# A change to a kernel

A Trainium2 kernel in raw Bass. Each change is traced through the code before it is run; then its result is given, and at the end why.

## The inputs

The reference program's inputs, by name, type and shape:

~~~text
x: float32 [8, 256, 128]
ctx_1024: float32 [8, 256, 128]
g_xattn: float32 [2]
g_ffn: float32 [2]
L0_xattn_Wq: float32 [128, 128]
L0_xattn_Wk: float32 [128, 128]
L0_xattn_Wv: float32 [128, 128]
L0_xattn_lambda_q1: float32 [4]
L0_xattn_lambda_q2: float32 [4]
L0_xattn_lambda_k1: float32 [4]
L0_xattn_lambda_k2: float32 [4]
L0_ffn_gate_w: float32 [128, 8]
L0_ffn_gate_b: float32 [8]
L0_ffn_w1: float32 [8, 128, 512]
L0_ffn_b1: float32 [8, 512]
L0_ffn_w2: float32 [8, 512, 128]
L0_ffn_b2: float32 [8, 128]
L1_xattn_ln_l_w: float32 [128]
L1_xattn_ln_l_b: float32 [128]
L1_xattn_ln_c_w: float32 [128]
L1_xattn_ln_c_b: float32 [128]
L1_xattn_Wq: float32 [128, 1024]
L1_xattn_Wkv: float32 [128, 2048]
L1_xattn_Wo: float32 [1024, 128]
L1_xattn_bo: float32 [128]
L1_ffn_W_lin: float32 [128, 128]
L1_ffn_b_lin: float32 [128]
L1_ffn_gate_w: float32 [8, 128]
L1_ffn_left: float32 [8, 128, 4]
L1_ffn_right: float32 [8, 4, 128]
~~~

## The kernel

This version passes the check below. Parts that the changes do not touch are left out, as marked.

~~~python
from contextlib import ExitStack
from math import exp
import concourse.bass as bass
from concourse import mybir
F32 = mybir.dt.float32
BF16 = mybir.dt.bfloat16
F16 = mybir.dt.float16
F32R = mybir.dt.float32r
ALU = mybir.AluOpType
ACT = mybir.ActivationFunctionType
AX = mybir.AxisListType
P = 128
BATCH, SEQ, DIM = 8, 256, 128
TILES = BATCH * SEQ // P
TPB = SEQ // P
BANK = 512
TPK = BANK // P
CHUNKS = TILES // TPK
EPS = 1e-5
SUBW, HEADS_A, HEADW_A = 4, 16, 8
ROWT, GROUPS = 4, 8
Q_PARTS = (0, 0, 0, 1, 1, 2)
K_PARTS = (0, 1, 2, 0, 1, 0)
PAIRS = len(Q_PARTS)
KROWS = PAIRS * SUBW
MROWS = 2
SLOTS = 3
VPARTS = 3
VCOLS = VPARTS * HEADW_A + 1
LAMBDA_INIT = 0.8
SCALE_A = SUBW ** -0.5
PRING = 8
LAG = 5
A_TILES = ROWT * GROUPS
B_TILES = 2 * GROUPS
QUARTER = 4
HALF = GROUPS // 2
LOADS = 2 * ROWT + 1
COMBINE_LINKS = 7
COMBINE_AT = 8
EXPERTS, CAP, FF = 8, 80, 512
FCH = FF // P
EROWS = EXPERTS * CAP
ECH = EROWS // P
EHALF = EROWS // 2
def lo_on_vector(b, k):
    if isinstance(b, int) and b == BATCH - 1:
        return k % 2 == 1
    return k % 4 == 3
LO_V = sum(lo_on_vector(0, t) for t in range(B_TILES))
LO_G = B_TILES - LO_V
WIDE, HEADS_B, HEADW_B = 1024, 16, 64
PAIRS_B = HEADS_B // 2
SCALE_B = HEADW_B ** -0.5
CLIP = 11.0
RING_B = 4
LAG_B = 2
HEADC_B = HEADW_B + 1
VMID_B, VLOW_B = HEADC_B, HEADC_B + HEADW_B
VCOLS_B = VLOW_B + HEADW_B
AHEAD_B = 2
JOBS_V = 4
V_AT = 2
RING_QK = 4
JOBS_FIRST = [("qk", 0)] + [("v", j) for j in range(JOBS_V)] + [("qk", 1)]
def jobs_with(m, last):
    jobs = [] if last and m + AHEAD_B >= PAIRS_B else [("qk", (m + AHEAD_B) % PAIRS_B, (m + AHEAD_B) // PAIRS_B)]
    if not last and 0 <= m - V_AT < JOBS_V:
        jobs.append(("v", m - V_AT, 1))
    return jobs
JOBS_B = sum(len(jobs_with(m, False)) for m in range(PAIRS_B))
assert JOBS_B % 2 == 0 and len(JOBS_FIRST) % 2 == 0
def job_count(b, m, last=False):
    return b * JOBS_B + (len(JOBS_FIRST) + sum(len(jobs_with(i, last)) for i in range(m)))
def jobs_for_pair(b, m, last=False):
    if m >= AHEAD_B:
        return job_count(b, m - AHEAD_B, last) + 1
    if isinstance(b, int) and b == 0:
        return JOBS_FIRST.index(("qk", m)) + 1
    return job_count(b - 1, PAIRS_B - AHEAD_B + m) + 1
RANK = 4
ER = EXPERTS * RANK
class Chain:
    def __init__(self, eng, sem):
        self.eng, self.sem, self.n, self.base = eng, sem, 0, 0
    def mark(self, ins):
        ins.then_inc(self.sem, 1)
        self.n += 1
    def follow(self):
        self.eng.wait_ge(self.sem, self.base + self.n)
    def link(self, ins):
        self.mark(ins)
        self.follow()
def batches(eng, step, chain=None, links=0):
    step(0, 0, 0, True, False)
    turns = (BATCH - 2) // SLOTS
    with eng.Fori(0, turns) as i:
        if chain:
            start, chain.base = chain.n, i * (SLOTS * links)
        for j in range(1, SLOTS + 1):
            step(i * SLOTS + j, j % SLOTS, i + j // SLOTS, False, False)
    if chain:
        assert chain.n - start == SLOTS * links
        chain.n, chain.base = start + turns * SLOTS * links, 0
    step(BATCH - 1, (BATCH - 1) % SLOTS, (BATCH - 1) // SLOTS, False, True)
def batch_pairs(eng, step, chain=None, links=0):
    step(0, 0, True, False)
    turns = (BATCH - 2) // 2
    with eng.Fori(0, turns) as i:
        if chain:
            start, chain.base = chain.n, i * (2 * links)
        for j in (1, 2):
            step(i * 2 + j, j % 2, False, False)
    if chain:
        assert chain.n - start == 2 * links
        chain.n, chain.base = start + turns * 2 * links, 0
    step(BATCH - 1, (BATCH - 1) % 2, False, True)
def build(nc, I, out):
    with ExitStack() as ctx:
        def sb(name, shape, dt=F32, scope=ctx):
            return scope.enter_context(nc.sbuf_tensor(name, shape, dt))
        def sem(name):
            return ctx.enter_context(nc.semaphore(name))
        ps = ctx.enter_context(nc.psum_tensor("ps", [P, 8, BANK], F32))
        BANK_A, BANK_B, BANK_O, BANK_M = (0, 1), (2, 4), 6, 7
        ident = sb("ident", [P, P])
        identb = sb("identb", [P, P], BF16)
        x = sb("x", [P, TILES, DIM])
        cx = sb("cx", [P, TILES, DIM])
        eps = sb("eps", [P, 2])
        stat = sb("stat", [P, TILES, 6])
        mv = sb("mv", [P, TILES, 2])
        std = sb("std", [P, TILES])
        rstd = sb("rstd", [P, TILES])
        cT = sb("cT", [P, TILES, P])
        w3 = sb("w3", [P, 3, DIM])
        w3T = sb("w3T", [P, 3, DIM])
        lam_in = sb("lam_in", [P, 4, SUBW])
# ... lines 139 to 148 left out
        lnf = sb("lnf", [P, 4])
# ... lines 150 to 162 left out
        before = sb("before", [P, P], BF16)
# ... lines 164 to 200 left out
        prior = sb("prior", [P, EXPERTS, TILES], BF16, ffn0)
# ... lines 202 to 219 left out
        xn2 = sb("xn2", [P, TILES, DIM], F32, attn1)
        latT = sb("latT", [P, TILES, P], F32, attn1)
        tok_b = [sb(f"tok_b{i}", [P, 2, SEQ], F32, attn1) for i in range(2)]
        tok_parts = [[sb(f"tok_parts{i}_{p}", [P, 2, SEQ], F32R, attn1) for p in range(2)] for i in range(2)]
# ... lines 224 to 237 left out
        xn3 = sb("xn3", [P, TILES, DIM], F32, ffn1)
# ... lines 239 to 249 left out
        qk_dram = nc.dram_tensor("qk_dram", [2, ROWT, (KROWS + MROWS) * GROUPS, TILES * P], BF16).ap()
# ... lines 251 to 254 left out
        var_ready, std_ready, xn_ready = sem("var_ready"), sem("std_ready"), sem("xn_ready")
# ... lines 256 to 266 left out
        pv_done, o_saved = sem("pv_done"), sem("o_saved")
        m_split, m_turned, m_copied = sem("m_split"), sem("m_turned"), sem("m_copied")
        ld_ffn, ld_experts = sem("ld_ffn"), sem("ld_experts")
        x1_ready, xn1_split = sem("x1_ready"), sem("xn1_split")
        ffn_consts = sem("ffn_consts")
        bT_full, bT_out = sem("bT_full"), sem("bT_out")
        xT_full, xT_out = sem("xT_full"), sem("xT_out")
# ... lines 274 to 279 left out
        y_full, y_biased, yrow_full, yrow_out, y_split = sem("y_full"), sem("y_biased"), sem("yrow_full"), sem("yrow_out"), sem("y_split")
        moe_full, moe_used = sem("moe_full"), sem("moe_used")
        ld_l1 = sem("ld_l1")
        ones1_ready = sem("ones1_ready")
        ctxT_full, ctxT_out = sem("ctxT_full"), sem("ctxT_out")
        batch_loaded = [sem(f"batch_loaded{i}") for i in range(2)]
        weights_split, tok_high, tok_split = sem("weights_split"), sem("tok_high"), sem("tok_split")
# ... lines 287 to 299 left out
        JOBS = [("w", 0)] + [(what, c) for c in range(CHUNKS) for what in ("cT", "xT", "q", "k", "v")]
        job_at = {job: n for n, job in enumerate(JOBS)}
        def hi_of(k):
            return pexp[k % PRING][:].bitcast(BF16).rearrange("p r n (t two) -> p r n t two", two=2)[:, :, :, :, 1]
        def clip_hi_of(m):
            return pclip[m % RING_B][:].bitcast(BF16).rearrange("p n r (t two) -> p n r t two", two=2)[:, :, :, :, 1]
        def proj_bank(n):
            return ps[:, (5, 7)[n % 2], :]
        def qk_pieces(n, pair):
            bank, slot = proj_bank(n), pair % RING_QK
            rows = [slice(HEADW_B * r, HEADW_B * (r + 1)) for r in range(2)]
            return [([q[rows[r], r, :] for q in q_parts[slot]], bank[rows[r], 0:SEQ]) for r in range(2)] + \
                   [([k[:] for k in k_parts[slot]], bank[:, SEQ:2 * SEQ])]
        def v_piece(par, j, at):
            t, half = divmod(j, 2)
            return v1[par][:, t, 8 * half:8 * half + 8, at:at + HEADW_B]
        def by_head(bank):
            return bank.rearrange("p (h d) -> p h d", d=HEADW_B)
        def head_bank(k):
            return BANK_B[k % 2]
        @block.sync
        def _(sp):
# ... lines 322 to 324 left out
            for k, n in enumerate(("Wq", "Wk", "Wv")):
                sp.dma_start(w3[:, k, :], I["L0_xattn_" + n]).then_inc(ld_w, 16)
            sp.dma_start(cx[:], tok(I["ctx_1024"])).then_inc(ld_c, 16)
            for k, n in enumerate(("lambda_q1", "lambda_k1", "lambda_q2", "lambda_k2")):
                sp.dma_start(lam_in[:, k, :], I["L0_xattn_" + n].partition_broadcast(P)).then_inc(ld_small, 16)
# ... lines 330 to 348 left out
            def store_fill(c, stored):
                for side in range(2):
                    sp.dma_start(qk_dram[side, :, KROWS * GROUPS:, BANK * c:BANK * c + BANK], mfill[:, side, :]).then_inc(stored, 16)
            store_fill(0, qk_first)
            def store_parts(cols, done, stored):
                for side, which in enumerate((Q_PARTS, K_PARTS)):
                    sp.wait_ge(qk_split, 2 * done - 1 + side)
                    for pair, part in enumerate(which):
                        rows = slice(pair * SUBW * GROUPS, (pair + 1) * SUBW * GROUPS)
                        sp.dma_start(qk_dram[side, :, rows, cols], parts[:, side, part, cols]).then_inc(stored, 16)
# ... lines 359 to 361 left out
            def load_batch(b, s):
                for r in range(ROWT):
                    row = P // ROWT * r
                    for side, dst in enumerate((qaug[s][row:row + KROWS + MROWS, :, :],
                                                kaug[s][row:row + KROWS + MROWS, :, r, :])):
                        sp.dma_start(dst, qk_dram[side, r, :, bass.ds(b * SEQ, SEQ)].rearrange(
                            "(c g) t -> c g t", g=GROUPS)).then_inc(aug_loaded[s], 16)
                sp.dma_start(vbuf[s][:], vp[:, bass.ds(b * TPB, TPB), :, :]).then_inc(aug_loaded[s], 16)
            def m_rows(b, s, half):
                sp.wait_ge(m_copied, b * 2 + half + 1)
                for r in range(ROWT):
                    row = P // ROWT * r + KROWS
                    sp.dma_start(qaug[s][row:row + MROWS, HALF * half:HALF * half + HALF, :],
                                 mT[half][r * MROWS * HALF:(r + 1) * MROWS * HALF, :]).then_inc(m_loaded[s][half], 16)
# ... lines 376 to 389 left out
            with sp.Fori(0, (BATCH - 2) // SLOTS) as i:
                for j in range(1, SLOTS + 1):
                    b = i * SLOTS + j
                    m_rows(b, j % SLOTS, 1)
                    sp.wait_ge(pv_done, b * B_TILES)
                    load_batch(b + 2 if j < SLOTS else i * 2 + 5, (j + 2) % SLOTS)
                    m_rows(b + 1, (j + 1) % SLOTS, 0)
# ... lines 397 to 399 left out
            sp.dma_start(w2[:], I["L0_ffn_w2"].rearrange("e (c f) d -> f (e c) d", f=P)).then_inc(ld_experts, 16)
            def load_tokens(b, par):
                for side, src in enumerate((latT, cT)):
                    sp.dma_start(tok_b[par][:, side, :].rearrange("p (t n) -> p t n", n=P),
                                 src[:, bass.ds(b * TPB, TPB), :]).then_inc(batch_loaded[par], 16)
            sp.wait_ge(ctxT_out, CHUNKS)
            sp.wait_ge(xT_out, 2 * CHUNKS)
            load_tokens(0, 0)
            load_tokens(1, 1)
            with sp.Fori(0, (BATCH - 2) // 2) as i:
                for j in range(2):
                    sp.wait_ge(tok_split, i * 2 + (j + 1))
                    load_tokens(i * 2 + (j + 2), j)
            for c in range(CHUNKS):
# ... lines 414 to 416 left out
        @block.gpsimd
        def _(pool):
            c = Chain(pool, pool_self)
            c.link(nc.gpsimd.memset(ident[:], 0.0))
            c.link(nc.gpsimd.affine_select(out=ident[:], in_=ident[:], compare_op=ALU.not_equal, fill=1.0, base=0,
                                           pattern=[[-1, P]], channel_multiplier=1))
            nc.gpsimd.tensor_copy(identb[:], ident[:]).then_inc(consts_ready, 1)
            c.link(nc.gpsimd.memset(mfill[:, 0, :], 0.0))
            nc.gpsimd.memset(mfill[:, 1, :], 1.0).then_inc(fill_ready, 1)
# ... lines 426 to 430 left out
            for n in range(CHUNKS):
                pool.wait_ge(job_out, job_at[("v", n)] + 1)
                tiles = slice(TPK * n, TPK * n + TPK)
                heads = lambda ap: ap[:, tiles, :].rearrange("p t (h w) -> p (t h) w", w=HEADW_A)
# ... lines 435 to 437 left out
                c.link(nc.gpsimd.tensor_copy(vpart[1], heads(vres)))
                nc.gpsimd.tensor_tensor(vpart[2], heads(vres), vpart[1], ALU.subtract).then_inc(v_split, 1)
            nc.gpsimd.iota(iota_e[:], [[0, TILES], [1, EXPERTS]], base=0, channel_multiplier=0, allow_small_or_imprecise_dtypes=True)
            nc.gpsimd.iota(place0[:], [[CAP, EXPERTS], [0, TILES]], base=0, channel_multiplier=0, allow_small_or_imprecise_dtypes=True)
# ... lines 442 to 449 left out
            def step(b, s, turn, first, last):
                for k in range(B_TILES):
                    if not lo_on_vector(b, k):
                        pool.wait_ge(exp_done, b * B_TILES + k + 1)
                        nc.gpsimd.tensor_tensor(plo[k % PRING][:], pexp[k % PRING][:], hi_of(k), ALU.subtract).then_inc(lo_pool, 1)
# ... lines 455 to 471 left out
            def split_v(b, par, j):
                pool.wait_ge(v1_mid, b * JOBS_V + (j + 1))
                nc.gpsimd.tensor_tensor(v_piece(par, j, VLOW_B), by_head(v1res[j % 2][:]), v_piece(par, j, VMID_B),
                                        ALU.subtract).then_inc(v1_split, 1)
            for j in range(JOBS_V):
                split_v(0, 0, j)
            def step(b, par, first, last):
                for m in range(PAIRS_B):
                    pool.wait_ge(s_clip, b * PAIRS_B + (m + 1))
                    nc.gpsimd.tensor_tensor(pclo[m % RING_B][:], pclip[m % RING_B][:], clip_hi_of(m), ALU.subtract).then_inc(s_low, 1)
                    for what, j, ahead in jobs_with(m, last):
                        if what == "v":
                            split_v(b + ahead, 1 - par, j)
            batch_pairs(pool, step)
            pool.wait_ge(out_used, BATCH)
            nc.gpsimd.memset(twT[ER:ER + 1, :], 1.0).then_inc(twT_ones, 1)
            pool.wait_ge(xn_ready, CHUNKS * 5)
            pool.wait_ge(twT_ones, 1)
            for n in range(CHUNKS):
                pool.wait_ge(base_out, n + 1)
                tiles = slice(TPK * n, TPK * n + TPK)
                nc.gpsimd.tensor_tensor(x[:, tiles, :], x[:, tiles, :], base[:, tiles, :], ALU.add).then_inc(base_added, 1)
        @block.tensor
        def _(pe):
# ... lines 496 to 523 left out
            def score_a(b, s, a):
                g, r = a // ROWT, a % ROWT
                if not (isinstance(b, int) and b * A_TILES + a < 2):
                    pe.wait_ge(a_used, b * A_TILES + (a - 1))
                for t in range(TPB):
                    mm = nc.tensor.matmul(ps[:, BANK_A[a % 2], SEQ * t:SEQ * t + SEQ],
                                          qaug[s][:, g, P * t:P * t + P], kaug[s][:, g, r, :],
                                          start=True, stop=True)
                mm.then_inc(a_full, 1)
            def turn_max(b, half):
                pe.wait_ge(m_split, b * 2 + half + 1)
                if not (isinstance(b, int) and b * 2 + half < 1):
                    pe.wait_ge(m_copied, b * 2 + half)
                for t in range(TPB):
                    mm = nc.tensor.transpose(
                        ps[0:ROWT * MROWS * HALF, BANK_M, 0:SEQ // 2].bitcast(BF16)[:, P * t:P * t + P],
                        mpart[half][:, t, :, :, :], identb[:])
                mm.then_inc(m_turned, 1)
# ... lines 542 to 579 left out
            def turn_x(src, n):
                for i in range(CHUNKS):
                    pe.wait_ge(xn_ready, CHUNKS * n + i + 1)
                    for t in range(TPK):
                        mm = nc.tensor.transpose(ps[:, i, P * t:P * t + P], src[:, TPK * i + t, :], ident[:])
                    mm.then_inc(xT_full, 1)
# ... lines 586 to 614 left out
            nc.tensor.transpose(ps[:, 4, EXPERTS * FCH:EXPERTS * FCH + EXPERTS], b2_in[:],
                                ident[0:EXPERTS, 0:EXPERTS]).then_inc(bT_full, 1)
            turn_x(xn1, 1)
            pe.wait_ge(xT_out, CHUNKS)
            for t in range(TILES):
                mm = nc.tensor.matmul(ps[:, 5, EXPERTS * t:EXPERTS * t + EXPERTS], xT1[:, t, :], gate_w[:], start=True, stop=True)
            mm.then_inc(logits_full, 1)
            for i in range(CHUNKS):
                pe.wait_ge(xn_ready, CHUNKS * 2 + i + 1)
                for t in range(TPK):
                    mm = nc.tensor.transpose(ps[:, i, P * t:P * t + P], cx[:, TPK * i + t, :], ident[:])
                mm.then_inc(ctxT_full, 1)
            pe.wait_ge(mask_ready, 1)
            pe.wait_ge(ffn_consts, 1)
            nc.tensor.matmul(ps[:, 6, 0:EXPERTS * TILES], before[:], mask[:], start=True, stop=False)
            nc.tensor.matmul(ps[:, 6, 0:EXPERTS * TILES], onesb[:], prior[:], start=False, stop=True).then_inc(rank_full, 1)
            pe.wait_ge(diag_ready, 1)
            pe.wait_ge(ctxT_out, CHUNKS)
            for n in range(CHUNKS):
                nc.tensor.matmul(ps[:, n, :], onesh[:], diag[:, TPK * n:TPK * n + TPK, :], start=True, stop=True).then_inc(row_full, 1)
            pe.wait_ge(xn1_split, 1)
            for t in range(TILES):
# ... lines 637 to 663 left out
            for j in range(ECH):
                mm = nc.tensor.transpose(ps[:, 4 + j // 4, P * (j % 4):P * (j % 4) + P], yT[:, P * j:P * j + P], ident[:])
            mm.then_inc(yrow_full, 1)
            pe.wait_ge(y_split, 1)
            pe.wait_ge(onehotT_ready, 1)
            for t in range(TILES):
                if t >= 4:
# ... lines 671 to 673 left out
                        mm = nc.tensor.matmul(ps[:, t % 4, 0:DIM], onehotT[:, j, P * t:P * t + P], ypart[:, part, j, :],
                                              start=j == 0 and part == 0, stop=j == ECH - 1 and part == 2)
                mm.then_inc(moe_full, 1)
            turn_x(xn2, 3)
            pe.wait_ge(ld_l1, 16 * 8)
            pe.wait_ge(xT_out, 2 * CHUNKS)
            pe.wait_ge(ctxT_out, CHUNKS)
            pe.wait_ge(ones1_ready, 1)
            def project(count, n, what, j, b, par):
# ... lines 683 to 698 left out
            def scores(b, m, last):
                pe.wait_ge(proj_used, jobs_for_pair(b, m, last))
                if not (isinstance(b, int) and b * PAIRS_B + m < 2):
                    pe.wait_ge(s_exp, b * PAIRS_B + (m - 1))
                slot = m % RING_QK
                for t in range(TPB):
                    for i, (a, c) in enumerate(((0, 0), (0, 1), (1, 0))):
                        mm = nc.tensor.matmul(ps[:, 2 * (m % 2) + t, :], k_parts[slot][a][:, P * t:P * t + P],
                                              q_parts[slot][c][:], start=i == 0, stop=i == 2)
                mm.then_inc(s_full, 1)
# ... lines 709 to 726 left out
            def turn_o(b, par, m):
                pe.wait_ge(o_norm, b * PAIRS_B + (m + 1))
                if not (isinstance(b, int) and b * PAIRS_B + m < 1):
                    pe.wait_ge(oT_out, b * PAIRS_B + m)
                if m == 0 and not (isinstance(b, int) and b == 0):
                    pe.wait_ge(out_used, b)
                for t in range(TPB):
                    mm = nc.tensor.transpose(ps[:, 6, P * t:P * t + P],
                                             on[m % 2][:, t, :, :].rearrange("p r d -> p (r d)"), ident[:])
                mm.then_inc(oT_full, 1)
            def output(b, par):
                pe.wait_ge(oT_out, (b + 1) * PAIRS_B)
                for t in range(TPB):
                    for m in range(PAIRS_B):
                        mm = nc.tensor.matmul(ps[:, 6, P * t:P * t + P], oT[par][:, m, P * t:P * t + P], wo1[:, m, :],
                                              start=m == 0, stop=m == PAIRS_B - 1)
                mm.then_inc(out_full, 1)
# ... lines 744 to 747 left out
            def earlier(do, b, par, m, lag, first):
                if m >= lag:
                    do(b, par, m - lag)
                elif not first:
                    do(b - 1, 1 - par, PAIRS_B - lag + m)
# ... lines 753 to 776 left out
            pe.wait_ge(out_used, BATCH)
            nc.tensor.transpose(ps[:, 4, 0:P], wl_in[:], ident[:])
            nc.tensor.transpose(ps[:, 4, P:P + EXPERTS], gw_in[:], ident[0:EXPERTS, 0:EXPERTS]).then_inc(w1T_full, 1)
            turn_x(xn3, 4)
            pe.wait_ge(w1T_out, 1)
            pe.wait_ge(xT_out, 3 * CHUNKS)
            for t in range(TILES):
                mm = nc.tensor.matmul(ps[:, 5 + t // 8, (EXPERTS + ER) * (t % 8):(EXPERTS + ER) * (t % 8 + 1)], xT3[:, t, :], gl[:],
# ... lines 785 to 797 left out
            for t in range(TILES):
# ... lines 799 to 801 left out
                bank = ps[:, 4 + t % 4, 0:DIM]
                nc.tensor.matmul(bank, twT[:, P * t:P * t + P], right_b[:], start=True, stop=True).then_inc(lin_full, 1)
        @block.scalar
        def _(act):
            c = Chain(act, act_self)
            def job(what, n):
                act.wait_ge(job_full, job_at[(what, n)] + 1)
                return ps[:, job_at[(what, n)] % 8, :]
            def root(n, twice=False):
                act.wait_ge(var_ready, n + 1)
                if twice:
                    root_of = nc.scalar.activation(std[:], mv[:, :, 1], ACT.Sqrt, bias=eps[:, 1:2], scale=1 + EPS)
                else:
                    root_of = nc.scalar.activation(std[:], mv[:, :, 1], ACT.Sqrt, bias=eps[:, 0:1])
                root_of.then_inc(std_ready, 1)
            root(0)
            src = job("w", 0)
            for k in range(2):
                nc.scalar.activation(w3T[:, k, :].rearrange("p (r d g) -> p r g d", r=ROWT, g=GROUPS),
                                     src[:, P * k:P * k + P].rearrange("p (r g d) -> p r g d", r=ROWT, g=GROUPS), ACT.Copy)
            nc.scalar.activation(w3T[:, 2, :], src[:, 2 * P:3 * P], ACT.Copy).then_inc(job_out, 1)
            for what, n in JOBS[1:]:
                tiles, cols = slice(TPK * n, TPK * n + TPK), slice(BANK * n, BANK * n + BANK)
                dst = {"xT": xT[:, tiles, :], "cT": cT[:, tiles, :], "v": v32[:, tiles, :],
                       "q": qk32[:, 0, cols], "k": qk32[:, 1, cols]}[what]
                nc.scalar.activation(dst, job(what, n), ACT.Copy).then_inc(job_out, 1)
            act.wait_ge(lam_sum, 1)
            nc.scalar.activation(tg[:], gates[:], ACT.Tanh)
            nc.scalar.activation(lam_e[:], lam_s[:], ACT.Exp).then_inc(lam_exp, 1)
            def copy_max(b, half):
                act.wait_ge(m_turned, b * 2 + half + 1)
                nc.scalar.activation(mT[half][:], ps[0:ROWT * MROWS * HALF, BANK_M, 0:SEQ // 2].bitcast(BF16), ACT.Copy).then_inc(m_copied, 1)
            def save_o(b, s, q):
                act.wait_ge(pv_done, b * B_TILES + (q + 1) * QUARTER)
                nc.scalar.activation(oraw[s][:, :, q, :],
                                     ps[:, BANK_O, 0:TPB * ROWT * 2 * VCOLS].rearrange("p (a c) -> p a c", c=2 * VCOLS),
                                     ACT.Copy).then_inc(o_saved, 1)
# ... lines 839 to 861 left out
            batches(act, step)
            save_o(BATCH - 1, (BATCH - 1) % SLOTS, 2)
            save_o(BATCH - 1, (BATCH - 1) % SLOTS, 3)
            act.wait_ge(bT_full, 1)
            nc.scalar.activation(b1T[:], ps[:, 4, 0:EXPERTS * FCH], ACT.Copy)
            nc.scalar.activation(b2T[:], ps[:, 4, EXPERTS * FCH:EXPERTS * FCH + EXPERTS], ACT.Copy).then_inc(bT_out, 1)
            root(1)
            for n in range(CHUNKS):
                act.wait_ge(xT_full, n + 1)
                nc.scalar.activation(xT1[:, TPK * n:TPK * n + TPK, :], ps[:, n, :], ACT.Copy).then_inc(xT_out, 1)
            root(2)
            act.wait_ge(logits_max, 1)
            nc.scalar.activation(lg[:], lg[:], ACT.Exp).then_inc(logits_exp, 1)
            act.wait_ge(ld_l1, 16 * 8)
            for n in range(CHUNKS):
                act.wait_ge(ctxT_full, n + 1)
                nc.scalar.activation(cT[:, TPK * n:TPK * n + TPK, :], ps[:, n, :], ACT.Identity,
                                     bias=lnf[:, 3:4], scale=lnf[:, 2:3]).then_inc(ctxT_out, 1)
            for n in range(CHUNKS):
                act.wait_ge(row_full, n + 1)
                nc.scalar.activation(place_row[:, BANK * n:BANK * n + BANK], ps[:, n, :], ACT.Copy).then_inc(row_out, 1)
            act.wait_ge(onehot_used, TILES)
            for half in range(2):
# ... lines 885 to 891 left out
            nc.scalar.activation(yrow[:, 0:4, :], ps[:, 4, :], ACT.Copy)
            nc.scalar.activation(yrow[:, 4:ECH, :], ps[:, 5, 0:P], ACT.Copy).then_inc(yrow_out, 1)
            act.wait_ge(ld_l1, 16 * 8)
            root(3, twice=True)
            for n in range(CHUNKS):
                act.wait_ge(xT_full, CHUNKS + n + 1)
                nc.scalar.activation(latT[:, TPK * n:TPK * n + TPK, :], ps[:, n, :], ACT.Identity,
                                     bias=lnf[:, 1:2], scale=lnf[:, 0:1]).then_inc(xT_out, 1)
            def split_tokens(b, par):
                act.wait_ge(batch_loaded[par], (b - par) * 16 + 32)
                nc.scalar.activation(tok_parts[par][0][:], tok_b[par][:], ACT.Copy).then_inc(tok_high, 1)
            def copy_proj(count, n, what, j, par):
                act.wait_ge(proj_full, count + 1)
                if what == "qk":
                    for dst, src in qk_pieces(n, j):
                        last = nc.scalar.activation(dst[0], src, ACT.Copy)
                else:
                    last = nc.scalar.activation(v_piece(par, j, 0), by_head(proj_bank(n)), ACT.Copy)
                last.then_inc(proj_high, 1)
            def copy_oT(b, par, m):
                act.wait_ge(oT_full, b * PAIRS_B + (m + 1))
                nc.scalar.activation(oT[par][:, m, :], ps[:, 6, 0:SEQ], ACT.Copy).then_inc(oT_out, 1)
            act.wait_ge(ones1_ready, 1)
            split_tokens(0, 0)
            for n, (what, j) in enumerate(JOBS_FIRST):
                copy_proj(n, n, what, j, 0)
            def step(b, par, first, last):
                n = 0
                for m in range(PAIRS_B):
# ... lines 921 to 923 left out
                    nc.scalar.activation(pclip[m % RING_B][:], ps[:, 2 * (m % 2):2 * (m % 2) + 2, :].rearrange("p n (r t) -> p n r t", r=2),
                                         ACT.Exp, scale=SCALE_B).then_inc(s_exp, 1)
                    if m == 1 and not last:
                        split_tokens(b + 1, 1 - par)
# ... lines 928 to 934 left out
            batch_pairs(act, step)
            for m in range(PAIRS_B - LAG_B - 1, PAIRS_B):
                copy_oT(BATCH - 1, (BATCH - 1) % 2, m)
            act.wait_ge(w1T_full, 1)
            nc.scalar.activation(wlT[:], ps[:, 4, 0:P], ACT.Copy)
            nc.scalar.activation(gl[:, 0:EXPERTS], ps[:, 4, P:P + EXPERTS], ACT.Copy).then_inc(w1T_out, 1)
            root(4)
            for n in range(CHUNKS):
                act.wait_ge(xT_full, 2 * CHUNKS + n + 1)
                nc.scalar.activation(xT3[:, TPK * n:TPK * n + TPK, :], ps[:, n, :], ACT.Copy).then_inc(xT_out, 1)
            for n in range(CHUNKS):
                act.wait_ge(base_full, n + 1)
                nc.scalar.activation(base[:, TPK * n:TPK * n + TPK, :], ps[:, n, :], ACT.Copy, scale=tg[:, 3:4]).then_inc(base_out, 1)
            act.wait_ge(sc_shifted, 1)
            nc.scalar.activation(sc[:], sc[:], ACT.Exp).then_inc(sc_exp, 1)
            for n in range(CHUNKS):
                act.wait_ge(twT_full, n + 1)
                nc.scalar.activation(twT[0:ER, BANK * n:BANK * n + BANK], ps[0:ER, n, :], ACT.Copy).then_inc(twT_out, 1)
        @block.vector
        def _(dve):
            c = Chain(dve, dve_self)
            nc.vector.memset(eps[:, 0:1], EPS)
            nc.vector.memset(eps[:, 1:2], EPS * EPS)
            def stats(src, tiles=range(TILES)):
                for t in tiles:
                    last = nc.vector.bn_stats(stat[:, t, :], src[:, t, :])
                return last
            def variances(last):
                c.link(last)
                for t in range(TILES):
                    last = nc.vector.bn_aggr(mv[:, t, :], stat[:, t, :])
                last.then_inc(var_ready, 1)
            def norm(n, src, dst):
                dve.wait_ge(std_ready, n + 1)
                c.link(nc.vector.reciprocal(rstd[:], std[:]))
                for t in range(TILES):
                    last = nc.vector.tensor_scalar(dst[:, t, :], src[:, t, :], mv[:, t, 0:1], rstd[:, t:t + 1], ALU.subtract, ALU.mult)
                    if t % TPK == TPK - 1:
                        last.then_inc(xn_ready, 1)
# ... lines 974 to 993 left out
            def max_a(b, a):
                g, r = a // ROWT, a % ROWT
                dve.wait_ge(a_full, b * A_TILES + (a + 1))
                nc.vector.tensor_reduce(nmax[g // HALF][:, :, r, g % HALF],
                                        ps[:, BANK_A[a % 2], :].rearrange("p (t n) -> p t n", t=TPB),
                                        AX.X, ALU.max, negate=True).then_inc(a_used, 1)
            def split_max(b, half):
                dve.wait_ge(a_used, b * A_TILES + (half + 1) * (A_TILES // 2))
                whole = nmax[half][:].rearrange("p t r g -> p (t r) g")
                part = mpart[half][:].rearrange("p t r m g -> p (t r) m g")
                c.link(nc.vector.tensor_copy(part[:, :, 0, :], whole))
                nc.vector.tensor_tensor(part[:, :, 1, :], whole, part[:, :, 0, :], ALU.subtract).then_inc(m_split, 1)
            def combine(b, s, n):
                raw = oraw[s][:].rearrange("p a q (two c) -> p (a q two) c", two=2)
                part = [raw[:, :, HEADW_A * i:HEADW_A * (i + 1)] for i in range(VPARTS)]
                o = ov[:].rearrange("p a two w -> p (a two) w")
                r = rs[:].rearrange("p a two -> p (a two)")
                xb = x[:, bass.ds(b * TPB, TPB), :].rearrange("p t (h w) -> p (t h) w", w=HEADW_A)
                if n == 0:
                    dve.wait_ge(o_saved, b * 4 + 4)
                c.follow()
                if n == 0:
                    c.mark(nc.vector.tensor_tensor(o, part[1], part[2], ALU.add))
                if n == 1:
                    c.mark(nc.vector.tensor_tensor(o, o, part[0], ALU.add))
                if n == 2:
                    c.mark(nc.vector.reciprocal(r, raw[:, :, VCOLS - 1]))
                if n == 3:
                    c.mark(nc.vector.tensor_tensor(rs[:], rs[:], coef[:].unsqueeze(1).broadcast_to([P, TPB * ROWT * 4, 2]), ALU.mult))
                if n == 4:
                    c.mark(nc.vector.tensor_tensor(o, o, r.unsqueeze(2).broadcast_to([P, TPB * ROWT * 8, HEADW_A]), ALU.mult))
                if n == 5:
                    c.mark(nc.vector.tensor_tensor(ov[:, :, 0, :], ov[:, :, 0, :], ov[:, :, 1, :], ALU.add))
                if n == 6:
                    c.mark(nc.vector.tensor_tensor(xb, xb, ov[:, :, 0, :], ALU.add))
# ... lines 1029 to 1033 left out
            def step(b, s, turn, first, last):
                for k in range(B_TILES):
# ... lines 1036 to 1042 left out
                    if lo_on_vector(b, k):
                        dve.wait_ge(exp_done, b * B_TILES + (k + 1))
                        nc.vector.tensor_tensor(plo[k % PRING][:], pexp[k % PRING][:], hi_of(k), ALU.subtract).then_inc(lo_dve, 1)
                    if 0 <= k - COMBINE_AT < COMBINE_LINKS and not first:
                        combine(b - 1, (s - 1) % SLOTS, k - COMBINE_AT)
                    if last and k < COMBINE_AT:
                        stats(x, range(TILES - 2 * TPB)[k::COMBINE_AT])
                    if last and k == B_TILES - 1:
                        c.follow()
                        stats(x, range(TILES - 2 * TPB, TILES - TPB))
            batches(dve, step, c, COMBINE_LINKS + 2)
            for n in range(COMBINE_LINKS):
                combine(BATCH - 1, (BATCH - 1) % SLOTS, n)
            dve.wait_ge(dve_self, c.n)
            dve.wait_ge(aug_loaded[2], 3 * 16 * LOADS)
            nc.vector.tensor_copy(lam[:], lam[:]).then_inc(x1_ready, 1)
            variances(stats(x, range(TILES - TPB, TILES)))
            norm(1, x, xn1)
            variances(stats(cx))
            norm(2, cx, cx)
            wide = [P, TILES, EXPERTS]
            over_e = lambda ap: ap.unsqueeze(2).broadcast_to(wide)
            dve.wait_ge(logits_full, 1)
# ... lines 1066 to 1068 left out
            c.link(nc.vector.tensor_reduce(t16[:], lg[:], AX.X, ALU.max))
            nc.vector.tensor_tensor(lg[:], lg[:], over_e(t16[:]), ALU.subtract).then_inc(logits_max, 1)
            dve.wait_ge(logits_exp, 1)
            c.link(nc.vector.tensor_reduce(t16[:], lg[:], AX.X, ALU.add))
# ... lines 1073 to 1090 left out
            nc.vector.tensor_tensor(diag[:], ident[:].unsqueeze(1).broadcast_to([P, TILES, P]),
                                    place[:].unsqueeze(2).broadcast_to([P, TILES, P]), ALU.mult).then_inc(diag_ready, 1)
            for t in range(TILES):
                if t >= 4:
# ... lines 1095 to 1103 left out
                dve.wait_ge(h_full, e + 1)
                nc.vector.tensor_tensor(hidden[:, FCH * e:FCH * e + FCH, :], ps[:, e % 4, 0:FCH * CAP].rearrange("p (f c) -> p f c", f=FCH),
                                        b1T[:, FCH * e:FCH * e + FCH].unsqueeze(2).broadcast_to([P, FCH, CAP]), ALU.add).then_inc(h_biased, 1)
            for half in range(2):
                dve.wait_ge(y_full, half + 1)
                nc.vector.tensor_tensor(yT[:, EHALF * half:EHALF * half + EHALF].rearrange("p (e c) -> p e c", c=CAP),
                                        ps[:, 6 + half, 0:EHALF].rearrange("p (e c) -> p e c", c=CAP),
                                        b2T[:, 4 * half:4 * half + 4].unsqueeze(2).broadcast_to([P, 4, CAP]), ALU.add).then_inc(y_biased, 1)
            dve.wait_ge(yrow_out, 1)
            c.link(nc.vector.tensor_copy(ypart[:, 0], yrow[:]))
            c.link(nc.vector.tensor_tensor(yres[:], yrow[:], ypart[:, 0], ALU.subtract))
            c.link(nc.vector.tensor_copy(ypart[:, 1], yres[:]))
            nc.vector.tensor_tensor(ypart[:, 2], yres[:], ypart[:, 1], ALU.subtract).then_inc(y_split, 1)
            for t in range(TILES + 1):
                if t < TILES:
                    dve.wait_ge(moe_full, t + 1)
                    nc.vector.scalar_tensor_tensor(x[:, t, :], ps[:, t % 4, 0:DIM], gprob[:, t:t + 1], x[:, t, :], ALU.mult, ALU.add).then_inc(moe_used, 1)
                if t > 0:
                    dve.wait_ge(moe_used, t)
                    last = nc.vector.bn_stats(stat[:, t - 1, :], x[:, t - 1, :])
            variances(last)
            norm(3, x, xn2)
            low, high = exp(-CLIP), exp(CLIP)
            def split_tokens(b, par):
                dve.wait_ge(tok_high, b + 1)
                nc.vector.tensor_tensor(tok_parts[par][1][:], tok_b[par][:], tok_parts[par][0][:], ALU.subtract).then_inc(tok_split, 1)
            def copy_proj(count, n, what, j, b, par):
                dve.wait_ge(proj_high, count + 1)
                if what == "qk":
                    for dst, src in qk_pieces(n, j):
                        last = nc.vector.tensor_tensor(dst[1], src, dst[0], ALU.subtract)
                    last.then_inc(proj_used, 1)
                    return
                if not (isinstance(b, int) and b * JOBS_V + j < 2):
                    dve.wait_ge(v1_split, b * JOBS_V + (j - 1))
                rest = by_head(v1res[j % 2][:])
                nc.vector.tensor_tensor(rest, by_head(proj_bank(n)), v_piece(par, j, 0), ALU.subtract).then_inc(proj_used, 1)
                dve.wait_ge(proj_used, count + 1)
                nc.vector.tensor_copy(v_piece(par, j, VMID_B), rest).then_inc(v1_mid, 1)
            def norm_o(b, m):
                dve.wait_ge(o_full, b * PAIRS_B + (m + 1))
                src = ps[:, 4, 0:2 * TPB * HEADC_B].rearrange("p (a c) -> p a c", c=HEADC_B)
                c.link(nc.vector.reciprocal(rsum[m % 2][:], src[:, :, HEADW_B]))
                nc.vector.tensor_tensor(on[m % 2][:].rearrange("p t r d -> p (t r) d"), src[:, :, 0:HEADW_B],
                                        rsum[m % 2][:].unsqueeze(2).broadcast_to([P, 2 * TPB, HEADW_B]),
                                        ALU.mult).then_inc(o_norm, 1)
            def add_output(b):
                dve.wait_ge(out_full, b + 1)
                c.link(nc.vector.tensor_tensor(ysum[:], ps[:, 6, 0:SEQ].rearrange("p (t d) -> p t d", t=TPB),
                                               bo1[:].unsqueeze(1).broadcast_to([P, TPB, DIM]), ALU.add))
                xb = x[:, bass.ds(b * TPB, TPB), :]
                nc.vector.scalar_tensor_tensor(xb, ysum[:], tg[:, 1:2], xb, ALU.mult, ALU.add).then_inc(out_used, 1)
# ... lines 1156 to 1159 left out
            def tail(b, par, m, first):
                if m == LAG_B + 1 and not first:
                    add_output(b - 1)
                if m >= LAG_B:
                    norm_o(b, m - LAG_B)
                elif not first:
                    norm_o(b - 1, PAIRS_B - LAG_B + m)
# ... lines 1167 to 1184 left out
            add_output(BATCH - 1)
            dve.wait_ge(out_used, BATCH)
            variances(stats(x, range(TILES - TPB, TILES)))
            norm(4, x, xn3)
            dve.wait_ge(lt_full, 1)
            for half in range(2):
                last = nc.vector.tensor_copy(lt[:, 8 * half:8 * half + 8, :],
# ... lines 1192 to 1194 left out
            c.link(nc.vector.tensor_reduce(u16[:], logits, AX.X, ALU.max))
            nc.vector.tensor_tensor(sc[:], logits, over_e(u16[:]), ALU.subtract).then_inc(sc_shifted, 1)
            dve.wait_ge(sc_exp, 1)
            c.link(nc.vector.tensor_reduce(u16[:], sc[:], AX.X, ALU.add))
# ... lines 1199 to 1220 left out
INPUTS = ['x', 'ctx_1024', 'g_xattn', 'g_ffn', 'L0_xattn_Wq', 'L0_xattn_Wk', 'L0_xattn_Wv', 'L0_xattn_lambda_q1',
# ... lines 1222 to 1225 left out
def kernel(**inputs):
# ... lines 1227 to 1231 left out
    for name in INPUTS:
        a = np.ascontiguousarray(inputs[name])
        arrays["in_" + name] = a
        args[name] = nc.dram_tensor("in_" + name, a.shape, mybir.dt.from_np(a.dtype), kind="ExternalInput").ap()
    out = nc.dram_tensor("out", (BATCH, SEQ, DIM), F32, kind="ExternalOutput").ap()
# ... lines 1237 to 1240 left out
~~~

## The check

Each version is built for the chip and then run in the instruction-level simulator with its race detector on. The run must end, and the outputs must be finite and agree with the reference within bounds. A version can fail by a data race, a semaphore race, a deadlock, NaN or inf, wrong values, a read of memory that it has not written, or a refusal by the build. The simulator fills memory that was never written with NaN and refuses most reads of bytes that still belong to an earlier tile.

## Change 1, to the kernel above

~~~diff
--- before.py
+++ after.py
@@ -129,9 +129,14 @@
         cx = sb("cx", [P, TILES, DIM])
         eps = sb("eps", [P, 2])
         stat = sb("stat", [P, TILES, 6])
+        stat_c = sb("stat_c", [P, TILES, 6])
+        mv_c = sb("mv_c", [P, TILES, 2])
+        std_c = sb("std_c", [P, TILES])
+        rstd_c = sb("rstd_c", [P, TILES])
         mv = sb("mv", [P, TILES, 2])
         std = sb("std", [P, TILES])
         rstd = sb("rstd", [P, TILES])
+        table_in = sb("table_in", [P, 1])
         cT = sb("cT", [P, TILES, P])
         w3 = sb("w3", [P, 3, DIM])
         w3T = sb("w3T", [P, 3, DIM])
@@ -267,6 +272,7 @@
         pv_done, o_saved = sem("pv_done"), sem("o_saved")
         m_split, m_turned, m_copied = sem("m_split"), sem("m_turned"), sem("m_copied")
         ld_ffn, ld_experts = sem("ld_ffn"), sem("ld_experts")
+        ctx_var, ctx_std, cx_normed = sem("ctx_var"), sem("ctx_std"), sem("cx_normed")
         x1_ready, xn1_split = sem("x1_ready"), sem("xn1_split")
         ffn_consts = sem("ffn_consts")
         bT_full, bT_out = sem("bT_full"), sem("bT_out")
@@ -313,6 +319,8 @@
         def v_piece(par, j, at):
             t, half = divmod(j, 2)
             return v1[par][:, t, 8 * half:8 * half + 8, at:at + HEADW_B]
+        def first_tokens(src):
+            return src[:, 0:TPB, :].rearrange("p t n -> p (t n)")
         def by_head(bank):
             return bank.rearrange("p (h d) -> p h d", d=HEADW_B)
         def head_bank(k):
@@ -404,7 +412,6 @@
                                  src[:, bass.ds(b * TPB, TPB), :]).then_inc(batch_loaded[par], 16)
             sp.wait_ge(ctxT_out, CHUNKS)
             sp.wait_ge(xT_out, 2 * CHUNKS)
-            load_tokens(0, 0)
             load_tokens(1, 1)
             with sp.Fori(0, (BATCH - 2) // 2) as i:
                 for j in range(2):
@@ -417,6 +424,7 @@
         @block.gpsimd
         def _(pool):
             c = Chain(pool, pool_self)
+            nc.gpsimd.memset(table_in[:], 1.0)
             c.link(nc.gpsimd.memset(ident[:], 0.0))
             c.link(nc.gpsimd.affine_select(out=ident[:], in_=ident[:], compare_op=ALU.not_equal, fill=1.0, base=0,
                                            pattern=[[-1, P]], channel_multiplier=1))
@@ -485,7 +493,7 @@
             batch_pairs(pool, step)
             pool.wait_ge(out_used, BATCH)
             nc.gpsimd.memset(twT[ER:ER + 1, :], 1.0).then_inc(twT_ones, 1)
-            pool.wait_ge(xn_ready, CHUNKS * 5)
+            pool.wait_ge(xn_ready, CHUNKS * 4)
             pool.wait_ge(twT_ones, 1)
             for n in range(CHUNKS):
                 pool.wait_ge(base_out, n + 1)
@@ -619,17 +627,11 @@
             for t in range(TILES):
                 mm = nc.tensor.matmul(ps[:, 5, EXPERTS * t:EXPERTS * t + EXPERTS], xT1[:, t, :], gate_w[:], start=True, stop=True)
             mm.then_inc(logits_full, 1)
-            for i in range(CHUNKS):
-                pe.wait_ge(xn_ready, CHUNKS * 2 + i + 1)
-                for t in range(TPK):
-                    mm = nc.tensor.transpose(ps[:, i, P * t:P * t + P], cx[:, TPK * i + t, :], ident[:])
-                mm.then_inc(ctxT_full, 1)
             pe.wait_ge(mask_ready, 1)
             pe.wait_ge(ffn_consts, 1)
             nc.tensor.matmul(ps[:, 6, 0:EXPERTS * TILES], before[:], mask[:], start=True, stop=False)
             nc.tensor.matmul(ps[:, 6, 0:EXPERTS * TILES], onesb[:], prior[:], start=False, stop=True).then_inc(rank_full, 1)
             pe.wait_ge(diag_ready, 1)
-            pe.wait_ge(ctxT_out, CHUNKS)
             for n in range(CHUNKS):
                 nc.tensor.matmul(ps[:, n, :], onesh[:], diag[:, TPK * n:TPK * n + TPK, :], start=True, stop=True).then_inc(row_full, 1)
             pe.wait_ge(xn1_split, 1)
@@ -664,6 +666,12 @@
             for j in range(ECH):
                 mm = nc.tensor.transpose(ps[:, 4 + j // 4, P * (j % 4):P * (j % 4) + P], yT[:, P * j:P * j + P], ident[:])
             mm.then_inc(yrow_full, 1)
+            pe.wait_ge(yrow_out, 1)
+            for i in range(CHUNKS):
+                pe.wait_ge(cx_normed, i + 1)
+                for t in range(TPK):
+                    mm = nc.tensor.transpose(ps[:, 4 + i, P * t:P * t + P], cx[:, TPK * i + t, :], ident[:])
+                mm.then_inc(ctxT_full, 1)
             pe.wait_ge(y_split, 1)
             pe.wait_ge(onehotT_ready, 1)
             for t in range(TILES):
@@ -674,7 +682,7 @@
                         mm = nc.tensor.matmul(ps[:, t % 4, 0:DIM], onehotT[:, j, P * t:P * t + P], ypart[:, part, j, :],
                                               start=j == 0 and part == 0, stop=j == ECH - 1 and part == 2)
                 mm.then_inc(moe_full, 1)
-            turn_x(xn2, 3)
+            turn_x(xn2, 2)
             pe.wait_ge(ld_l1, 16 * 8)
             pe.wait_ge(xT_out, 2 * CHUNKS)
             pe.wait_ge(ctxT_out, CHUNKS)
@@ -777,7 +785,7 @@
             pe.wait_ge(out_used, BATCH)
             nc.tensor.transpose(ps[:, 4, 0:P], wl_in[:], ident[:])
             nc.tensor.transpose(ps[:, 4, P:P + EXPERTS], gw_in[:], ident[0:EXPERTS, 0:EXPERTS]).then_inc(w1T_full, 1)
-            turn_x(xn3, 4)
+            turn_x(xn3, 3)
             pe.wait_ge(w1T_out, 1)
             pe.wait_ge(xT_out, 3 * CHUNKS)
             for t in range(TILES):
@@ -814,6 +822,8 @@
                 else:
                     root_of = nc.scalar.activation(std[:], mv[:, :, 1], ACT.Sqrt, bias=eps[:, 0:1])
                 root_of.then_inc(std_ready, 1)
+            def load_table(func):
+                nc.scalar.activation(table_in[:], table_in[:], func)
             root(0)
             src = job("w", 0)
             for k in range(2):
@@ -862,6 +872,7 @@
             batches(act, step)
             save_o(BATCH - 1, (BATCH - 1) % SLOTS, 2)
             save_o(BATCH - 1, (BATCH - 1) % SLOTS, 3)
+            load_table(ACT.Sqrt)
             act.wait_ge(bT_full, 1)
             nc.scalar.activation(b1T[:], ps[:, 4, 0:EXPERTS * FCH], ACT.Copy)
             nc.scalar.activation(b2T[:], ps[:, 4, EXPERTS * FCH:EXPERTS * FCH + EXPERTS], ACT.Copy).then_inc(bT_out, 1)
@@ -869,14 +880,11 @@
             for n in range(CHUNKS):
                 act.wait_ge(xT_full, n + 1)
                 nc.scalar.activation(xT1[:, TPK * n:TPK * n + TPK, :], ps[:, n, :], ACT.Copy).then_inc(xT_out, 1)
-            root(2)
+            act.wait_ge(ctx_var, 1)
+            nc.scalar.activation(std_c[:], mv_c[:, :, 1], ACT.Sqrt, bias=eps[:, 0:1]).then_inc(ctx_std, 1)
+            load_table(ACT.Exp)
             act.wait_ge(logits_max, 1)
             nc.scalar.activation(lg[:], lg[:], ACT.Exp).then_inc(logits_exp, 1)
-            act.wait_ge(ld_l1, 16 * 8)
-            for n in range(CHUNKS):
-                act.wait_ge(ctxT_full, n + 1)
-                nc.scalar.activation(cT[:, TPK * n:TPK * n + TPK, :], ps[:, n, :], ACT.Identity,
-                                     bias=lnf[:, 3:4], scale=lnf[:, 2:3]).then_inc(ctxT_out, 1)
             for n in range(CHUNKS):
                 act.wait_ge(row_full, n + 1)
                 nc.scalar.activation(place_row[:, BANK * n:BANK * n + BANK], ps[:, n, :], ACT.Copy).then_inc(row_out, 1)
@@ -892,13 +900,24 @@
             nc.scalar.activation(yrow[:, 0:4, :], ps[:, 4, :], ACT.Copy)
             nc.scalar.activation(yrow[:, 4:ECH, :], ps[:, 5, 0:P], ACT.Copy).then_inc(yrow_out, 1)
             act.wait_ge(ld_l1, 16 * 8)
-            root(3, twice=True)
+            for n in range(CHUNKS):
+                act.wait_ge(ctxT_full, n + 1)
+                nc.scalar.activation(cT[:, TPK * n:TPK * n + TPK, :], ps[:, 4 + n, :], ACT.Identity,
+                                     bias=lnf[:, 3:4], scale=lnf[:, 2:3]).then_inc(ctxT_out, 1)
+            load_table(ACT.Sqrt)
+            act.wait_ge(ld_l1, 16 * 8)
+            root(2, twice=True)
             for n in range(CHUNKS):
                 act.wait_ge(xT_full, CHUNKS + n + 1)
                 nc.scalar.activation(latT[:, TPK * n:TPK * n + TPK, :], ps[:, n, :], ACT.Identity,
                                      bias=lnf[:, 1:2], scale=lnf[:, 0:1]).then_inc(xT_out, 1)
             def split_tokens(b, par):
-                act.wait_ge(batch_loaded[par], (b - par) * 16 + 32)
+                if isinstance(b, int) and b == 0:
+                    for side, src in enumerate((latT, cT)):
+                        last = nc.scalar.activation(tok_parts[par][0][:, side, :], first_tokens(src), ACT.Copy)
+                    last.then_inc(tok_high, 1)
+                    return
+                act.wait_ge(batch_loaded[par], (b - par) * 16 + par * 32)
                 nc.scalar.activation(tok_parts[par][0][:], tok_b[par][:], ACT.Copy).then_inc(tok_high, 1)
             def copy_proj(count, n, what, j, par):
                 act.wait_ge(proj_full, count + 1)
@@ -935,10 +954,11 @@
             batch_pairs(act, step)
             for m in range(PAIRS_B - LAG_B - 1, PAIRS_B):
                 copy_oT(BATCH - 1, (BATCH - 1) % 2, m)
+            load_table(ACT.Sqrt)
             act.wait_ge(w1T_full, 1)
             nc.scalar.activation(wlT[:], ps[:, 4, 0:P], ACT.Copy)
             nc.scalar.activation(gl[:, 0:EXPERTS], ps[:, 4, P:P + EXPERTS], ACT.Copy).then_inc(w1T_out, 1)
-            root(4)
+            root(3)
             for n in range(CHUNKS):
                 act.wait_ge(xT_full, 2 * CHUNKS + n + 1)
                 nc.scalar.activation(xT3[:, TPK * n:TPK * n + TPK, :], ps[:, n, :], ACT.Copy).then_inc(xT_out, 1)
@@ -1047,8 +1067,14 @@
                         combine(b - 1, (s - 1) % SLOTS, k - COMBINE_AT)
                     if last and k < COMBINE_AT:
                         stats(x, range(TILES - 2 * TPB)[k::COMBINE_AT])
+                    if last and k < B_TILES // 2:
+                        for t in (2 * k, 2 * k + 1):
+                            nc.vector.bn_stats(stat_c[:, t, :], cx[:, t, :])
                     if last and k == B_TILES - 1:
                         c.follow()
+                        for t in range(TILES):
+                            var = nc.vector.bn_aggr(mv_c[:, t, :], stat_c[:, t, :])
+                        var.then_inc(ctx_var, 1)
                         stats(x, range(TILES - 2 * TPB, TILES - TPB))
             batches(dve, step, c, COMBINE_LINKS + 2)
             for n in range(COMBINE_LINKS):
@@ -1058,8 +1084,6 @@
             nc.vector.tensor_copy(lam[:], lam[:]).then_inc(x1_ready, 1)
             variances(stats(x, range(TILES - TPB, TILES)))
             norm(1, x, xn1)
-            variances(stats(cx))
-            norm(2, cx, cx)
             wide = [P, TILES, EXPERTS]
             over_e = lambda ap: ap.unsqueeze(2).broadcast_to(wide)
             dve.wait_ge(logits_full, 1)
@@ -1104,6 +1128,12 @@
                 dve.wait_ge(h_full, e + 1)
                 nc.vector.tensor_tensor(hidden[:, FCH * e:FCH * e + FCH, :], ps[:, e % 4, 0:FCH * CAP].rearrange("p (f c) -> p f c", f=FCH),
                                         b1T[:, FCH * e:FCH * e + FCH].unsqueeze(2).broadcast_to([P, FCH, CAP]), ALU.add).then_inc(h_biased, 1)
+            dve.wait_ge(ctx_std, 1)
+            c.link(nc.vector.reciprocal(rstd_c[:], std_c[:]))
+            for t in range(TILES):
+                last = nc.vector.tensor_scalar(cx[:, t, :], cx[:, t, :], mv_c[:, t, 0:1], rstd_c[:, t:t + 1], ALU.subtract, ALU.mult)
+                if t % TPK == TPK - 1:
+                    last.then_inc(cx_normed, 1)
             for half in range(2):
                 dve.wait_ge(y_full, half + 1)
                 nc.vector.tensor_tensor(yT[:, EHALF * half:EHALF * half + EHALF].rearrange("p (e c) -> p e c", c=CAP),
@@ -1122,10 +1152,15 @@
                     dve.wait_ge(moe_used, t)
                     last = nc.vector.bn_stats(stat[:, t - 1, :], x[:, t - 1, :])
             variances(last)
-            norm(3, x, xn2)
+            norm(2, x, xn2)
             low, high = exp(-CLIP), exp(CLIP)
             def split_tokens(b, par):
                 dve.wait_ge(tok_high, b + 1)
+                if isinstance(b, int) and b == 0:
+                    for side, src in enumerate((latT, cT)):
+                        last = nc.vector.tensor_tensor(tok_parts[par][1][:, side, :], first_tokens(src), tok_parts[par][0][:, side, :], ALU.subtract)
+                    last.then_inc(tok_split, 1)
+                    return
                 nc.vector.tensor_tensor(tok_parts[par][1][:], tok_b[par][:], tok_parts[par][0][:], ALU.subtract).then_inc(tok_split, 1)
             def copy_proj(count, n, what, j, b, par):
                 dve.wait_ge(proj_high, count + 1)
@@ -1185,7 +1220,7 @@
             add_output(BATCH - 1)
             dve.wait_ge(out_used, BATCH)
             variances(stats(x, range(TILES - TPB, TILES)))
-            norm(4, x, xn3)
+            norm(3, x, xn3)
             dve.wait_ge(lt_full, 1)
             for half in range(2):
                 last = nc.vector.tensor_copy(lt[:, 8 * half:8 * half + 8, :],
~~~

### Trace

1. Diff hunks in order.
- New SBUF tensors `stat_c`, `mv_c`, `std_c`, `rstd_c`, `table_in`, and new semaphores `ctx_var`, `ctx_std`, `cx_normed`.
- New helper `first_tokens` views tiles 0..1 of a tensor as [P, 256].
- SP drops `load_tokens(0, 0)`.
- Pool adds a memset of `table_in`; its late `xn_ready` wait falls from 20 to 16.
- PE moves the `cx` transposes from banks 0..3 to banks 4..7, after `yrow_out`; the wait on `ctxT_out` before the row matmuls goes; `turn_x` indices become 2 and 3.
- ACT adds `load_table`, writes `std_c`, moves the `cT` copies, renumbers roots, and splits batch 0 straight from `latT` and `cT`; the `batch_loaded` threshold changes.
- DVE takes `cx` statistics in the last attention step, normalises `cx` after the expert loop, renumbers norms, and splits batch 0 directly.

2. Space: per partition `stat_c` is 384 B, `mv_c` 128, `std_c` and `rstd_c` 64 each, `table_in` 4: 644 B before padding. The growth is small and the total cannot be formed.

3. Does `table_in` have a writer before its first read? The Pool memset precedes the linked `ident` work and `consts_ready`. PE's first transposes use `ident`, and ACT's `job_full` waits follow PE; PE's wait on `consts_ready` is in left-out lines. The first `load_table(ACT.Sqrt)` comes far later.
In place, the values run sqrt(1)=1, exp(1)=2.72, 1.65, 1.28: finite.
Is the second call ordered after the first? The first precedes `root(1)`, whose `std_ready` feeds `norm(1)`, then `xn_ready`, then `xT_full`, on which ACT waits before the second. The third follows `logits_exp` and `row_full`. The fourth is after all attention batches. These round trips order each read after the earlier write.

4. `cx` statistics: with B_TILES=16, k=0..7 gives t=0..15, all TILES. The branch runs only in `step(BATCH - 1, ...)`. The early `cT` jobs have already consumed `cx`, so the load lies far behind.
Does `bn_aggr` see finished `stat_c`? Combines are marked at k=8..14, after the last `bn_stats` on `cx`; at k=15 `c.follow()` waits for those marks. VectorE is a strict FIFO by the Trainium skill's PSUM page, and the marked instructions come later in that queue. `var.then_inc(ctx_var, 1)` follows all sixteen aggregations. Chain counts stay: no added instruction in the step marks the chain.

5. `std_c`: ACT waits `ctx_var` 1, reads `mv_c` and writes `std_c` with `ctx_std`. DVE waits `ctx_std` 1, links the reciprocal, then rewrites `cx`; t=3, 7, 11, 15 raise `cx_normed` to 4. PE asks for 1, 2, 3, 4. DVE does this before its y work, and PE needs `yrow_out` first, which needs that y work. No cycle appears in printed lines.

6. PSUM at the new site. Banks 4 and 5 hold the row transposes; ACT copies both and raises `yrow_out`, on which PE waits. Banks 6 and 7 hold y; DVE reads them into `yT`, and the transposes into 4 and 5 read all of `yT`. Their wait on `y_biased` is in left-out lines, which this diff does not touch. The moe matmuls then use banks `t % 4`, disjoint from 4..7. Before `project`, PE waits `ctxT_out` CHUNKS.
For the deleted wait: the row matmuls in banks 0..3 now follow `turn_x(xn1, 1)`, whose copies are covered by `pe.wait_ge(xT_out, CHUNKS)`. That bank question closes.

7. Counts. `var_ready` is now 1 initial, 2 for x, 3 after moe, 4 at the end; `root(2)` wants 3 and `root(3)` wants 4. `norm(2)` wants `std_ready` 3. `xn_ready` totals are 4, 8, 12, 16; `turn_x(xn2, 2)` wants 9..12, `turn_x(xn3, 3)` 13..16, and Pool wants 16. All meet.
`ctxT_full` reaches 4 before ACT's copies end; PE then goes on to moe, so `root(2)` is eventually fed.

8. `batch_loaded`: par 1, b=1 wants 32; b=3 wants 64; b=7 wants 128. Par 0, b=2 wants 32, the first load now on that buffer; b=4 wants 64; b=6 wants 96. SP still waits `tok_split` 1 before loading batch 2, and DVE raises it once for batch 0. The thresholds agree with the loads.

9. Batch 0's direct split. ACT runs, per chunk, `nc.scalar.activation(latT[:, TPK * n:TPK * n + TPK, :], ...).then_inc(xT_out, 1)`. Then come `act.wait_ge(ones1_ready, 1)` and `split_tokens(0, 0)`, whose first read is `first_tokens(latT)`: tiles 0..1, bytes 0..1023 per partition, written by the n=0 copy.
Who orders that read after that write? Formerly SP waited `xT_out` 8, issued the load, and ACT waited `batch_loaded[0]` at 32: a complete round trip. Both the load and the wait are gone for b=0.

10. Could ACT's intervening waits replace it? After the n=0 copy, ACT waits `xT_full` 6, 7, 8. PE's `turn_x` raises these after `xn_ready` 10, 11, 12 and writes banks 1..3; it waits on no `xT_out` in that loop. DVE's `norm(2)` waits on another engine only at `std_ready` 3, raised before any `latT` copy. None carries the completion of the copy.
`ones1_ready` is raised in left-out lines; its name and PE's use concern ones, and nothing printed ties it to `latT`.

11. Could the queue order itself suffice? ACT starts in FIFO order, but the language's rule is that same-engine waits are often required because pipelines are deep. The Trainium skill's VectorE page reports stale same-engine reads without a semaphore, including a ScalarE accumulator output used as the next op's `scale` operand. Three other copies stand between here, so stale bytes may be unlikely on silicon, but no ordering edge exists.
The kernel itself waits on its own engine even with an instruction between: `dve.wait_ge(moe_used, t)` before `bn_stats` of tile t-1, with tile t's update between. The same form, a self wait on `xT_out`, is absent on ACT.

12. Does the `cT` half share the fault? Its copies precede `root(2)` on ACT, whose `std_ready` leads through `norm(2)` and PE to ACT's wait on `xT_full` 5. That is a round trip, so `cT` is ordered.
DVE's batch 0 subtraction waits `tok_high` 1, from an ACT instruction later than all `latT` and `cT` copies in a FIFO engine. It is ordered too. [P, 256] shapes match on both sides, all in SBUF.

13. Weighing: banks, counts and thresholds close. The one open place is ACT reading `latT` tiles 0..1 after its own chunk-0 write, with no semaphore wait carrying that write's completion unless the unseen producer of `ones1_ready` does. The values would probably be right in simulation, so the race detector should be what objects. The forecast is a data race on `latT`, in SBUF.

Verdict before the run: it fails with a data race (chance of passing: 24 in 100).

### Result

The version failed with a data race.

~~~text
RaceCondition: Single-core race (core 0)
READ(latT) without proper synchronization with prior op WRITE(latT) which is Activation instruction #236, but this READ is only synchronized with Activation instructions through #235.
Prior Instruction I-7339 : ACT Activation wait:S[xT_full]>=5 out=[dt.float32@latT_set:[[2048, 128], [1, 512]]] in=[dt.float32@ps_set:[[4096, 128], [1, 512]], dt.float32@lnf_set+1:[[4, 128], [1, 1]], dt.float32@lnf_set:[[4, 128], [1, 1]], 0] func=ActivationFunctionType.Identity  update:S[xT_out]++1
Current Instruction I-7347 : ACT Activation wait:S[ones1_ready]>=1 out=[dt.float32r@tok_parts0_0_set:[[512, 128], [1, 256]]] in=[dt.float32@latT_set:[[2048, 128], [1, 256]], 0, 1, 0] func=ActivationFunctionType.Copy 
~~~

## Trying a fix

Steps 9 to 11 found this fault. The prior write, #236, is the chunk 0 copy into `latT` (`xT_full` >= 5); the current read is `split_tokens(0, 0)`, side 0, ordered only through #235. ACT needs a wait on `xT_out` itself.

~~~diff
--- before.py
+++ after.py
@@ -932,4 +932,5 @@
                 nc.scalar.activation(oT[par][:, m, :], ps[:, 6, 0:SEQ], ACT.Copy).then_inc(oT_out, 1)
             act.wait_ge(ones1_ready, 1)
+            act.wait_ge(xT_out, 2 * CHUNKS)
             split_tokens(0, 0)
             for n, (what, j) in enumerate(JOBS_FIRST):
~~~

`xT_out` gets 4 from the `xT1` copies and 4 from the `latT` copies, all issued by ACT before the wait, so 8 is reachable and covers every `latT` write. The `xT3` increments follow the wait, so no semaphore race arises. `cT` was already ordered, and DVE inherits the order through `tok_high`. No space is added. The remaining risk is a fault in the later attention or final layer that the first stop hid; the counts there close. Chance of passing: 90 in 100.

The patched version passed the check.

The pass confirms that a wait on `xT_out` orders the read of `latT`, and the patch cures the fault. It adds more order than needed: the read touches chunk 0, for which `CHUNKS + 1` would do. The patched version was not run on a chip.

## Why change 1 failed

A read on the engine that wrote the bytes still needs a wait that carries the write's completion, or an explicit drain. The rule comes from the message, and the language states that same-engine waits are often required. Before the change SP waited `xT_out` 8, and ACT waited for the load that followed.

On a chip (not run) harm is unlikely. Three 512-column ACT copies stand between, ACT is strict FIFO, and the Trainium skill's ScalarE page has back-to-back ACTIVATEs overlap by about 93 ns. Its VectorE page measured stale same-engine reads in consecutive ops.

The trace in hindsight. The forecast was right. Steps 9 to 11 decided it, and they hold. Recounted: 644 B, thresholds 32, 64, 128 and 32, 64, 96, `xn_ready` 9 to 12 and 13 to 16, and bytes 0 to 1023 all hold. The result settles the doubt over `ones1_ready`: the failing read waits on it and is still unordered. Step 12 on the `cT` half is borne out by the message: the read is ordered through #235, which is `root(2, twice=True)`, just before the chunk 0 copy, and ACT issues the `cT` copies before it. The pass alone would not show it, since the wait for `xT_out` 8 comes after those copies too. Step 6 leaves the `y_biased` wait on left-out lines, and step 3 the `consts_ready` wait; the patched version touches neither.

To carry over. When a change replaces a DMA staging copy by a direct read on the engine that wrote the source, check that some wait still carries that write's completion; the removed DMA's semaphore may have been the only one, and queue order alone does not satisfy this race detector.
